# A change to a kernel

A Trainium2 kernel in raw Bass. Each change is traced through the code before it is run; then its result is given, and at the end why.

## The inputs

The reference program's inputs, by name, type and shape:

~~~text
x: float32 [4, 512, 512]
ctx_2048: float32 [4, 64, 512]
itok_Sx4_0_63: int32 [512, 4]
g_xattn: float32 [2]
g_ffn: float32 [2]
L0_xattn_desc_router: float32 [64, 512]
L0_xattn_W_q: float32 [512, 512]
L0_xattn_b_q: float32 [512]
L0_ffn_gate_w: float32 [32, 512]
L0_ffn_bias: float32 [32]
L0_ffn_w_gate: float32 [32, 256, 512]
L0_ffn_w_up: float32 [32, 256, 512]
L0_ffn_w_down: float32 [32, 512, 256]
L0_ffn_sg: float32 [256, 512]
L0_ffn_su: float32 [256, 512]
L0_ffn_sd: float32 [512, 256]
L1_ffn_router_w: float32 [8, 512]
L1_ffn_gate_w: float32 [8, 512, 352]
L1_ffn_up_w: float32 [8, 512, 352]
L1_ffn_down_w: float32 [8, 352, 512]
L1_ffn_s_gate_w: float32 [512, 704]
L1_ffn_s_gate_b: float32 [704]
L1_ffn_s_up_w: float32 [512, 704]
L1_ffn_s_up_b: float32 [704]
L1_ffn_s_down_w: float32 [704, 512]
L1_ffn_s_down_b: float32 [512]
~~~

## The kernel

This version passes the check below. Parts that the changes do not touch are left out, as marked.

~~~python
import numpy as np
import concourse.bass as bass
from concourse import mybir
from contextlib import ExitStack
F32 = mybir.dt.float32
I32 = mybir.dt.int32
U32 = mybir.dt.uint32
ALU = mybir.AluOpType
ACT = mybir.ActivationFunctionType
AX = mybir.AxisListType
T = 16
D = 512
E0, K0, I0, CAP = 32, 6, 256, 192
# ... lines 14 to 26 stand in the diff
    c[:, C_ID:C_ID + 128] = np.eye(128)
    c[:, C_U:C_U + 128] = (p[:, None] < p[None, :])
    c[:, C_ONE:C_ONE + 128] = 1.0
    c[:, C_IOTA:C_IOTA + 64] = np.arange(64)
    c[:, C_TOK:C_TOK + T] = p[:, None] + 128 * np.arange(T)
    c[:, C_TR:C_TR + T * K0] = TRASH0 + p[:, None] + 128 * np.arange(T * K0)
    allowed = np.arange(64)[None, :] <= (p[:, None] - 64)
    c[:, C_CM:C_CM + 64] = allowed * (32.0 ** -0.5)
# ... lines 35 to 40 stand in the diff
    l1[:, 0] = 2048 + np.arange(len(l1)) % 128
    return c, l0, l1
class Engine:
    def __init__(self, sem, chain=False):
        self.sem, self.count, self.todo, self.chain = sem, 0, [], chain
    def op(self, fn, *waits, sig=True):
        if self.chain and self.count:
            waits = (*waits, (self.sem, self.count))
        if sig:
            self.count += 1
        self.todo.append((fn, waits, (self.sem, 1) if sig else None))
        return (self.sem, self.count)
    def play(self, eng):
        seen = {}
        for fn, waits, sig in self.todo:
            for w in waits:
# ... lines 57 to 65 left out
class Landing:
    def __init__(self, sem):
        self.sem, self.count = sem, 0
    def dma(self, q, fn, *waits):
        self.count += 16
        q.todo.append((fn, waits, (self.sem, 16)))
        return (self.sem, self.count)
def program(nc, a, out):
    with ExitStack() as ctx:
        big = ctx.enter_context(nc.sbuf_tensor("big", [128, 53120], F32))
        PB = [ctx.enter_context(nc.psum_tensor(f"pb{i}", [128, 512], F32)) for i in range(8)]
        def sem(name):
            return ctx.enter_context(nc.semaphore(name))
        def land(name):
            return Landing(sem(name))
        pe, act, dve, pool, sp = (Engine(sem(n), n in ("s_act", "s_dve")) for n in ("s_pe", "s_act", "s_dve", "s_pool", "s_sp"))
        HN = nc.dram_tensor("hn_rows", [ROWS, D], F32, kind="Internal").ap()
        HN2 = nc.dram_tensor("hn2_rows", [ROWS, D], F32, kind="Internal").ap()
        ACC = nc.dram_tensor("acc_rows", [ROWS, D], F32, kind="Internal").ap()
        ACC2 = nc.dram_tensor("acc2_rows", [ROWS, D], F32, kind="Internal").ap()
        LIST0 = nc.dram_tensor("list0_rows", [TRASH0 + T * K0 * 128, 2], F32, kind="Internal").ap()
        LIST1 = nc.dram_tensor("list1_rows", [(E1 * 16 + 1) * 128, 2], F32, kind="Internal").ap()
        def S(off, *shape, p0=0, p1=128):
            n = int(np.prod(shape))
            v = big[p0:p1, off:off + n]
            if len(shape) == 2:
                v = v.rearrange("p (a b) -> p a b", a=shape[0])
            if len(shape) == 3:
                v = v.rearrange("p (a b c) -> p a b c", a=shape[0], b=shape[1])
            return v
        REST = E1 * WE1
        W1 = S(0, REST)
        def taker(start, end):
            at = [start]
# ... lines 100 to 107 left out
        CON = keep(NCONST)
        CTX = keep(4, D)
        TG, GVAL, IDS, WSL = keep(4), keep(4), keep(64), keep(64)
        ident = CON[:, C_ID:C_ID + 128]
        RING = keep.at[0]
        ring = taker(RING, 53120)
        WR = [ring(WE0) for _ in range(4)]
        YS = [ring(D, p1=HALF) for _ in range(4)]
        SW0 = WR[2]
        early = taker(RING + 3 * WE0, RING + 4 * WE0)
        WQ, DT, BQB = early(4, D), early(4, 64), early(4, 128)
# ... lines 119 to 125 stand in the diff
            c = {"XN": [one(D), one(D)], "HT": one(4, 512), "SC": one(4, 64)}
            r = one.at[0]
            one.at[0] += 1536
            c["WTS"], c["WTS2"], c["WT"] = S(r, 4, 64), S(r + 256, 4, 64), S(r + 512, D, p1=64)
# ... lines 130 to 134 left out
            c["ST"], c["MV"], c["RS"], c["R2"] = one(4, 6), one(4, 2), one(4), one(4)
            c["MX"], c["MI"] = one(4, 8), one(4, 8).bitcast(U32)
            c["P12"], c["IDF"] = one(4, 2), one(4, 8)
            c["WK"], c["DEN"], c["ADR"], c["VA"] = one(4, K0), one(4, 1), one(4, K0), one(4, K0)
# ... lines 139 to 169 stand in the diff
        l_r0 = land("l_r0")
        load(l_r0, act, RW0, a["rw0"])
        t_r0 = load(l_r0, act, BIA, a["bias"])
        t_sw = load(land("l_sw0"), sp, SW0, a["sw0"])
        load(l_init, sp, LIST0[0:TRASH0, :].rearrange("(a b) c -> a (b c)", a=64), a["l0"].rearrange("(a b) c -> a (b c)", a=64))
        load(l_init, sp, LIST1.rearrange("(a b) c -> a (b c)", a=E1 * 16 + 1), a["l1"].rearrange("(a b) c -> a (b c)", a=E1 * 16 + 1))
        for tab in (HN, HN2, ACC, ACC2):
            t_init = load(l_init, sp, tab[2048:ROWS, :], a["zero"])
        l_wr = [land(f"l_wr{i}") for i in range(4)]
        st = {}
        for e_ in range(2):
# ... lines 181 to 184 left out
        tk = {}
        def matrix():
            def mrows(e):
                for m in range(4):
                    for k in range(4):
                        i = e.matmul(PB[6][:, m * 64:(m + 1) * 64], WQ[:, k, m * 128:(m + 1) * 128], DT[:, k, :],
                                     start=(k == 0), stop=(k == 3))
                return i
            t_m = pe.op(mrows, t_w)
            t_bq = dve.op(lambda e: e.tensor_copy(BQB, BQ.unsqueeze(2).broadcast_to([128, 4, 128])), t_w)
            def cbrow(e):
                for k in range(4):
                    i = e.matmul(PB[7][:, 0:64], BQB[:, k, :], DT[:, k, :], start=(k == 0), stop=(k == 3))
                return i
            t_cb = pe.op(cbrow, t_bq, t_w)
            tk["early"] = t_cb
            yield 1
            tk["msb"] = act.op(lambda e: e.activation(MSB.rearrange("p a b -> p (a b)"), PB[6][:, 0:256], ACT.Copy), t_m)
            t = dve.op(lambda e: e.tensor_copy(ITF, ITI), t_it)
            TM = CH[3]["WTS"]
            yield 1
            for k in range(4):
                dst = NCB if k == 0 else TM
                t = dve.op(lambda e, k=k, dst=dst: e.tensor_tensor(dst, io4, ITF[:, :, k:k + 1].broadcast_to([128, 4, 64]), ALU.is_equal), t, t_con)
                if k:
                    t = dve.op(lambda e: e.tensor_tensor(NCB, NCB, TM, ALU.max), t)
                yield 1
            t = dve.op(lambda e: e.tensor_scalar(NCB, NCB, 1.0, 1e30, ALU.subtract, ALU.mult), t)
            t_cb = dve.op(lambda e: e.tensor_scalar(CB, PB[7][:, 0:64], QS, None, ALU.mult), t_cb)
            tk["ncb"] = dve.op(lambda e: e.tensor_tensor(NCB, NCB, CB.unsqueeze(1).broadcast_to([128, 4, 64]), ALU.add), t, t_cb)
            yield 1
        def rstd(RS, R2, var, t):
            t = dve.op(lambda e: e.tensor_scalar(R2, var, 1e-5, None, ALU.add), t)
            t = act.op(lambda e: e.activation(RS, R2, ACT.Ln), t)
            t = act.op(lambda e: e.activation(RS, RS, ACT.Exp, scale=-0.5), t)
            t = dve.op(lambda e: e.tensor_scalar(R2, R2, -0.5, None, ALU.mult), t)
            yield 1
            t = dve.op(lambda e: e.tensor_tensor(R2, R2, RS, ALU.mult), t)
            t = dve.op(lambda e: e.tensor_tensor(R2, R2, RS, ALU.mult), t)
            t = dve.op(lambda e: e.scalar_tensor_tensor(out=RS, in0=R2, scalar=1.5, in1=RS, op0=ALU.add, op1=ALU.mult), t)
            tk["rs"] = t
            yield 1
        def stats(c, xs, waits):
            n = len(xs)
            for i, x in enumerate(xs):
                dve.op(lambda e, i=i, x=x: e.bn_stats(c["ST"][:, i, :], x), *waits)
                t = dve.op(lambda e, i=i: e.bn_aggr(c["MV"][:, i, :], c["ST"][:, i, :]))
                yield 1
            yield from rstd(c["RS"][:, 0:n], c["R2"][:, 0:n], c["MV"][:, 0:n, 1], t)
        def norm(c, j, dst, x, *waits):
            return dve.op(lambda e: e.tensor_scalar(dst, x, c["MV"][:, j, 0:1], c["RS"][:, j:j + 1], ALU.subtract, ALU.mult), *waits)
        def flip(src, ps, *waits):
            def f(e):
# ... lines 238 to 244 stand in the diff
            return act.op(lambda e: e.activation(d, src, ACT.Copy), *waits)
        def back(dst_ps, w, rows, ht, tmp, p0, free0, free1, *waits):
            def f(e):
                for k in range(4):
                    r = e.matmul(p0[0:rows, :], w[:, k, :], ht[:, k, :], start=(k == 0), stop=(k == 3))
                return r
            t = pe.op(f, free0, *waits)
            t_m = t
            yield 1
            t = act.op(lambda e: e.activation(tmp[0:rows, :], p0[0:rows, :], ACT.Copy), t)
            t_c = t
            def g(e):
                for j in range(4):
                    r = e.transpose(dst_ps[:, j * rows:(j + 1) * rows], tmp[0:rows, j * 128:(j + 1) * 128], ident[0:rows, 0:rows])
                return r
            t = pe.op(g, t, free1)
            tk["back"] = (t_m, t_c, t)
            yield 1
        l_hn = [[land(f"l_hn{b}{j}") for j in range(2)] for b in range(4)]
        l_acc = [[land(f"l_as{b}{j}") for j in range(2)] for b in range(4)]
# ... lines 265 to 276 stand in the diff
            for j in range(4):
                t_n = norm(c, j, c["XN"][j % 2], xs[j], t_rs, *xf[j % 2])
                t_f = flip(c["XN"][j % 2], P[j % 2], t_n, free[j % 2])
                xf[j % 2] = [t_f]
# ... lines 281 to 285 left out
            t_sc = dve.op(lambda e: e.scalar_tensor_tensor(out=c["SC"], in0=P[1][:, 0:256].rearrange("p (a b) -> p a b", a=4), scalar=QS, in1=NCB, op0=ALU.mult, op1=ALU.add), t, tk["ncb"])
# ... lines 287 to 315 left out
            free = [t_wt, t_sc]
# ... lines 317 to 325 left out
            for j in range(4):
                t_n = norm(c, j, c["XN"][j % 2], xs[j], t_rs, *xf[j % 2])
# ... lines 328 to 335 left out
            t_ht = free[1]
            t_xn = xf
# ... lines 338 to 341 left out
            tl = t
# ... lines 343 to 358 left out
            dve.op(lambda e: e.reciprocal(EA, LN_), t)
            dve.op(lambda e: e.tensor_tensor(EA, EA, LG, ALU.mult))
            dve.op(lambda e: e.tensor_tensor(EA, EA, LN_, ALU.add))
            dve.op(lambda e: e.tensor_scalar(LG, EA, 0.5, None, ALU.mult))
# ... lines 363 to 370 stand in the diff
                    def f(e, m=m, q=q):
                        base = 1024 * q
                        for k in range(4):
                            r = e.matmul(P[q][:, :], SW0[:, base + k * 256 + m * 128:base + k * 256 + (m + 1) * 128], c["HT"][:, k, :], start=(k == 0), stop=(k == 3))
                        return r
                    t = pe.op(f, t_sw, t_ht, free[q])
                    if q == 0:
                        ts = act.op(lambda e: e.activation(c["SS"], P[0][:, :], ACT.Silu), t, t_ss)
# ... lines 379 to 381 left out
                t_ss = free[1]
# ... lines 383 to 385 left out
            for j in range(4):
# ... lines 387 to 393 left out
                free[j % 2] = dve.op(lambda e, j=j: e.scalar_tensor_tensor(out=c["XN"][j % 2], in0=P[j % 2][:, :], scalar=TG[:, 2:3], in1=xs[j], op0=ALU.mult, op1=ALU.add), t, *xf[j % 2])
                t_d = load(l_acc[b][j % 2], sp, ACC[i * 128:(i + 1) * 128, :], c["XN"][j % 2], free[j % 2])
                accs0.append(t_d)
                xf[j % 2] = [t_d]
# ... lines 398 to 404 stand in the diff
            for j in range(4):
                dve.op(lambda e, j=j: e.max(c["MX"][:, j, :], sel[:, j, :]), *t_sel)
                dve.op(lambda e, j=j: e.max_index(c["MI"][:, j, :], c["MX"][:, j, :], sel[:, j, :]))
                if j % 2:
# ... lines 409 to 414 left out
            def cnt(e):
# ... lines 416 to 419 left out
            dve.op(lambda e: e.tensor_tensor(TMv, OHv, val.unsqueeze(2).broadcast_to(sh), ALU.mult))
            dve.op(lambda e: e.tensor_reduce(WK, TMv, AX.X, ALU.add))
            dve.op(lambda e: e.tensor_reduce(DEN, WK, AX.X, ALU.add))
            yield 1
# ... lines 424 to 430 stand in the diff
                dve.op(lambda e: e.memset(cc[:, 0, :], 0.0))
            else:
                pv = CCx[:, b - 1, :].rearrange("p (t e) -> p t e", e=ne)
                dve.op(lambda e: e.tensor_copy(cc[:, 0, :], pv[:, 4, :]), t_ccx[b - 1])
# ... lines 435 to 437 left out
            tk["cnt"] = dve.op(lambda e: e.tensor_tensor(MS, cc[:, 0:4, :], P[0][:, 0:n].rearrange("p (t e) -> p t e", e=ne), ALU.add))
# ... lines 439 to 451 left out
            tk["route"] = t
            lists = LIST0 if layer == 0 else LIST1
            for j in range(4):
                for k in range(kk):
# ... lines 456 to 496 stand in the diff
            tc = []
            for h in range(2):
                s = (2 * e_ + h) % 4
                def f(e, s=s, h=h):
                    for k in range(4):
                        r = e.transpose(PB[h][:, k * HALF:(k + 1) * HALF], G[s][:, k * 128:(k + 1) * 128], ident[0:HALF, 0:HALF])
                    return r
                t = pe.op(f, tg_[h], pxt[h])
                g_free[s] = t
                src = PB[h][:, 0:4 * HALF].rearrange("p (k t) -> p k t", k=4)
                dst = XT[e_ % 2][:, :, h * HALF:(h + 1) * HALF]
                if h == 0:
                    t = act.op(lambda e, src=src, dst=dst: e.activation(dst, src, ACT.Copy), t, xt_free[e_ % 2])
                else:
                    t = dve.op(lambda e, src=src, dst=dst: e.tensor_copy(dst, src), t, xt_free[e_ % 2])
# ... lines 512 to 517 stand in the diff
            def f(e):
                for ps, base in ((pg, 0), (pu, 1024)):
                    for m in range(2):
                        for k in range(4):
# ... lines 522 to 526 left out
            ts = act.op(lambda e: e.activation(sl, pg[:, 0:2 * CAP], ACT.Silu), t, pgu[e_ % 2])
            td = dve.op(lambda e: e.tensor_tensor(inn, sl, pu[:, 0:2 * CAP], ALU.mult), ts, in_free[e_ % 2])
            pgu[e_ % 2] = td
            st[e_].append(td)
        def down(e_):
            nonlocal t_add
            td = st[e_][3]
            new = [None, None]
            for h in range(2):
# ... lines 536 to 547 left out
                new[h] = l_add[h].dma(pool, lambda e, s=s, h=h: e.indirect_dma_start(
                    ACC, bass.IndirectOffsetOnAxis(ap=IDI[0:HALF, 2 * e_ + h:2 * e_ + h + 1], axis=0), YS[s], None, compute_op=ALU.add),
                    ty, *t_add, t_ids, *t_acc_rows, t_init)
                ys_free[s] = new[h]
# ... lines 552 to 564 stand in the diff
                fetch(e_ + 2)
            down(e_)
            if e_ + 4 < E0:
                fetch_w(e_ + 4)
# ... lines 569 to 589 stand in the diff
            c = {"OH": late(4, 2 * E1), "TM": late(4, 2 * E1), "PR": late(4, E1), "MS": late(4, E1)}
            c["ST"], c["MV"], c["RS"], c["R2"] = late(4, 6), late(4, 2), late(4), late(4)
            c["MX"], c["MI"], c["IDF"] = late(4, 8), late(4, 8).bitcast(U32), late(4, 8)
            c["WK"], c["DEN"], c["ADR"], c["VA"] = late(4, K1), late(4, 1), late(4, K1), late(4, K1)
            c1.append(c)
        recs = [(late(4, K1, 2), late(4, K1).bitcast(I32)) for _ in range(4)]
        NB, NC, NTL = late(8), late(8), late(8)
# ... lines 597 to 665 stand in the diff
                    r = e.matmul(Q[k // 2][:, (k % 2) * 256:(k % 2 + 1) * 256], HC[:, k, :], BD[:, k, :], start=True, stop=True)
                return r
            t = pe.op(fs, t_h, t_bd, q_free[1])
            tl["s"] = t
            yield 1
            for q in range(2):
                src = Q[q][:, :].rearrange("p (g s) -> p g s", s=64)
                dve.op(lambda e, q=q, src=src: e.tensor_tensor(PP[:, 8 * q:8 * q + 8, :], src, mask_m, ALU.mult), t)
                t2 = dve.op(lambda e, q=q: e.tensor_tensor(PP[:, 8 * q:8 * q + 8, :], PP[:, 8 * q:8 * q + 8, :], mask_a, ALU.add))
                yield 1
            dve.op(lambda e: e.tensor_reduce(SMX, PP, AX.X, ALU.max))
# ... lines 677 to 686 stand in the diff
            yield 1
            def fp(e):
                for j in range(8):
                    r = e.transpose(Q[j // 4][:, (j % 4) * 128:(j % 4 + 1) * 128], PP[:, 2 * j:2 * j + 2, :].rearrange("p a b -> p (a b)"), ident)
# ... lines 691 to 693 left out
            for j in range(2):
                t_pt = act.op(lambda e, j=j: e.activation(PTt[:, 4 * j:4 * j + 4, :].rearrange("p a b -> p (a b)"), Q[j][:, :], ACT.Copy), t, tl.get("o"))
            yield 1
            def fo(e):
# ... lines 698 to 725 stand in the diff
            dve.op(lambda e: e.tensor_reduce(PRM, lgv, AX.X, ALU.max), t)
            t = dve.op(lambda e: e.tensor_tensor(PR, lgv, PRM.unsqueeze(2).broadcast_to([128, 4, E1]), ALU.subtract))
            t_q = t
            t = act.op(lambda e: e.activation(PR, PR, ACT.Exp), t)
# ... lines 730 to 739 left out
        def slots():
# ... lines 741 to 770 left out
            l_b = land("l_lb1")
            t = l_b.dma(pool, lambda e: e.indirect_dma_start(
                LB1, None, LIST1.rearrange("(a b) c -> a (b c)", b=128), bass.IndirectOffsetOnAxis(ap=BLI[0:NT, :], axis=0)), t, tk["list1"], t_init)
            LB1v = LB1.rearrange("p (a b) -> p a b", b=2)
# ... lines 775 to 792 stand in the diff
                un[0] += 1
                pg, pu = PB[2 * u], PB[2 * u + 1]
                for q, ps in ((0, pg), (1, pu)):
                    def f(e, m=m, w=w, q=q, ps=ps):
                        for k in range(4):
                            r = e.matmul(ps[0:w, :], SGU[:, q, k, m * 128:m * 128 + w], ht[:, k, :], start=(k == 0), stop=(k == 3))
                        return r
                    t = pe.op(f, t_sgu, tl[("ht", b)], ups[u], t_end0d, t_end0a)
# ... lines 801 to 811 stand in the diff
                        kp = 128 if k < 5 else 65
# ... lines 813 to 855 stand in the diff
        nt_free = [t_sh1] * 2
        ys_free = [t_sh1] * 3
# ... lines 858 to 868 stand in the diff
                for k in range(4):
# ... lines 870 to 876 stand in the diff
            pg, pu = PB[2 + 2 * (n % 2)], PB[3 + 2 * (n % 2)]
            def f(e):
                r0 = e.value_load(ETK[0:1, n:n + 1], min_val=0, max_val=7 * WE1)
                regs[n] = r0
# ... lines 881 to 886 left out
            ts = act.op(lambda e: e.activation(SL1[n % 2], pg[:, 0:I1], ACT.Silu), t, sl_free[n % 2])
            td = dve.op(lambda e: e.tensor_tensor(IN1[n % 2], SL1[n % 2], pu[:, 0:I1], ALU.mult), ts, inn_free[n % 2])
# ... lines 889 to 903 left out
        def down_1(n):
# ... lines 905 to 912 left out
            nt_free[n % 2] = t
            ty = act.op(lambda e: e.activation(YS1[n % 3], PB[6 + n % 2][:, :], ACT.Copy, scale=WSL[:, n:n + 1]), t, ys_free[n % 3], t_wsl1)
            p_y[n % 2] = ty
            t_add = l_add[0].dma(pool, lambda e: e.indirect_dma_start(
# ... lines 917 to 924 stand in the diff
            if n + 1 < NT:
                turn1(n + 1)
            if n + 2 < NT:
                fetch1(n + 2)
# ... lines 929 to 934 left out
        sp.op(lambda e: e.wait_ge(l_out.sem, l_out.count) or e, sig=False)
        @block.tensor
        def _(e):
            pe.play(e)
        @block.vector
        def _(e):
            dve.play(e)
        @block.scalar
        def _(e):
            act.play(e)
        @block.gpsimd
        def _(e):
            pool.play(e)
        @block.sync
        def _(e):
            sp.play(e)
def kernel(**inp):
# ... lines 952 to 962 left out
    we0 = np.concatenate([cols(sw(v["L0_ffn_w_gate"], 1, 2)), cols(sw(v["L0_ffn_w_up"], 1, 2)), cols(sw(v["L0_ffn_w_down"], 1, 2))], axis=-1)
    sw0 = np.concatenate([cols(v["L0_ffn_sg"].T), cols(v["L0_ffn_su"].T), cols(v["L0_ffn_sd"].T)], axis=-1)
    we1 = np.concatenate([cols(v["L1_ffn_gate_w"]), cols(v["L1_ffn_up_w"]), cols(v["L1_ffn_down_w"])], axis=-1)
    sd1 = np.zeros((768, D), np.float32)
    sd1[0:SI] = v["L1_ffn_s_down_w"]
    sd1[SI] = v["L1_ffn_s_down_b"]
    sb1 = np.zeros((2, 768), np.float32)
    sb1[0, 0:SI] = v["L1_ffn_s_gate_b"]
    sb1[1, 0:SI] = v["L1_ffn_s_up_b"]
    con, l0, l1 = constants()
# ... lines 973 to 995 left out
~~~

## The check

Each version is built for the chip and then run in the instruction-level simulator with its race detector on. The run must end, and the outputs must be finite and agree with the reference within bounds. A version can fail by a data race, a semaphore race, a deadlock, NaN or inf, wrong values, a read of memory that it has not written, or a refusal by the build. The simulator fills memory that was never written with NaN and refuses most reads of bytes that still belong to an earlier tile.

## Change 1, to the kernel above

~~~diff
--- before.py
+++ after.py
@@ -14,13 +14,16 @@
 HALF = CAP // 2
 E1, K1, I1, SI = 8, 2, 352, 704
 NT = 39
+DEL0, RATE0, LAG0, AUX = 10, 0.5, 2, 3
 WE0 = 3072
 WE1 = 4352
 ROWS = 2048 + 192
 TRASH0 = E0 * CAP
 C_ID, C_U, C_ONE, C_IOTA, C_TOK, C_TR, C_CM, C_CA, C_I39 = 0, 128, 256, 384, 448, 464, 560, 624, 688
 C_INV = 688 + NT * 8
-NCONST = C_INV + 128
+C_TK1 = C_INV + 128
+NCONST = C_TK1 + 16
+TILES = [0, 1, 2, 4, 5, 6, 8, 9, 10, 12, 13, 14, 3, 7, 11, 15]
 def constants():
     c = np.zeros((128, NCONST), np.float32)
     p = np.arange(128)
@@ -35,6 +38,7 @@
     c[:, C_CA:C_CA + 64] = np.where(allowed, 0.0, -10000.0)
     c[:, C_I39:C_I39 + NT * 8] = np.repeat(np.arange(NT), 8)
     c[:, C_INV:C_INV + 128] = 1.0 / 64
+    c[:, C_TK1:C_TK1 + 16] = p[:, None] + 128 * np.array(TILES)
     l0 = np.zeros((TRASH0, 2), np.float32)
     l0[:, 0] = 2048 + np.arange(TRASH0) % CAP
     l1 = np.zeros(((E1 * 16 + 1) * 128, 2), np.float32)
@@ -119,7 +123,7 @@
         one = taker(0, REST)
         X = one(T, D)
         MSB, NCB, RW0, BIA = one(4, 64), one(4, 64), one(4, E0), one(E0)
-        BQ, CB, ITF, CC = one(4), one(64), one(4, 4), one(4, 5 * E0)
+        BQ, CB, ITF, CC = one(4), ring(64), one(4, 4), one(4, 5 * E0)
         ITI = one(4, 4).bitcast(I32)
         CH = []
         for b in range(4):
@@ -139,31 +143,38 @@
             c["REC"], c["ADI"] = one(4, K0, 2), one(4, K0).bitcast(I32)
             CH.append(c)
         two = taker(0, T * D)
-        G = [two(D, p1=HALF) for _ in range(4)]
+        G = [one(D, p1=HALF), one(D, p1=HALF), two(D, p1=HALF), two(D, p1=HALF)]
         XT = [two(4, CAP) for _ in range(2)]
         IN0 = [two(2, CAP) for _ in range(2)]
         SL0 = [two(2, CAP) for _ in range(2)]
-        LB = two(HALF, 2, p1=64)
+        LB = ring(HALF, 2, p1=64)
         block = ctx.enter_context(nc.Block())
         l_con, l_w, l_x = land("l_con"), land("l_w"), [land(f"l_x{i}") for i in range(4)]
         l_init = land("l_init")
         def load(l, q, dst, src, *waits):
             return l.dma(q, lambda e: e.dma_start(dst, src), *waits)
         def merge(*chains):
-            live, n = list(chains), 0
+            live, n = [[d, r, ch, 0.0] for d, r, ch in chains], 0
             while live:
-                for ch in list(live):
-                    if n >= ch[0] and next(ch[1], None) is None:
-                        live.remove(ch)
+                for c in list(live):
+                    if n < c[0]:
+                        continue
+                    c[3] += c[1]
+                    while c[3] >= 1:
+                        c[3] -= 1
+                        if next(c[2], None) is None:
+                            live.remove(c)
+                            break
                 n += 1
         l_it = land("l_it")
-        t_con = load(land("l_con0"), act, CON, a["con"])
-        load(l_w, act, WQ, a["wq"].rearrange("(k p) d -> p k d", p=128))
+        t_gv = load(land("l_gv"), act, GVAL, a["g"])
+        t_id = load(land("l_id"), act, CON[:, 0:128], a["con"][:, 0:128])
+        load(l_w, act, DT, a["descT"])
+        load(l_w, act, BQ, a["bq"])
+        t_w = load(l_w, act, WQ, a["wq"].rearrange("(k p) d -> p k d", p=128))
+        t_con = load(land("l_con0"), act, CON[:, 128:NCONST], a["con"][:, 128:NCONST])
         for b in range(4):
             load(l_x[b], sp, X[:, 4 * b:4 * b + 4, :], a["x"][b].rearrange("(t p) d -> p t d", p=128))
-        load(l_w, act, DT, a["descT"])
-        t_w = load(l_w, act, BQ, a["bq"])
-        t_gv = load(land("l_gv"), act, GVAL, a["g"])
         t_it = load(l_it, act, ITI, a["itok"].rearrange("(t p) k -> p t k", p=128))
         load(l_con, act, CTX[0:64], a["ctx"].rearrange("b s d -> s b d"))
         t_ctx = load(l_con, act, CTX[64:128], a["ctx"].rearrange("b s d -> s b d"))
@@ -238,7 +249,7 @@
                 for k in range(4):
                     r = e.transpose(ps[:, k * 128:(k + 1) * 128], src[:, k * 128:(k + 1) * 128], ident)
                 return r
-            return pe.op(f, t_con, *waits)
+            return pe.op(f, t_id, *waits)
         def evac(j, dst, ps, *waits):
             src = ps[:, :].rearrange("p (k t) -> p k t", k=4)
             d = dst[:, :, j * 128:(j + 1) * 128]
@@ -265,12 +276,12 @@
         l_sc = land("l_sc0")
         t_cc = [None] * 4
         t_end = [None] * 4
-        rows0, accs0 = [], []
+        rows0, accs0, done = [], [], {}
         def chain0(b):
             c = CH[b]
             P = [PB[2 * b], PB[2 * b + 1]]
             xs = [X[:, 4 * b + j, :] for j in range(4)]
-            free = [tk["ncb"] if b == 3 else None, tk["ncb"] if b == 3 else None]
+            free = [tk["ncb"], tk["ncb"]] if b == 3 else [None, None]
             xf = [[], []]
             yield from stats(c, xs, [(l_x[b].sem, 16)])
             t_rs = tk["rs"]
@@ -363,8 +374,13 @@
             t = dve.op(lambda e: e.tensor_tensor(BS, LG, BIA.unsqueeze(1).broadcast_to([128, 4, E0]), ALU.add))
             yield 1
             yield from route(c, b, E0, K0, BS, LG, TG[:, 2:3], 1.5, [t_c, t_q, t_lg], P, CC, t_cc, 0)
-            t_route = tk["cnt"]
-            t_ss = tk["route"]
+            done[b] = (tk["cnt"], tk["route"], t_ht, t_xn)
+            yield 1
+        def shared0(b):
+            c = CH[b]
+            P = [PB[2 * b], PB[2 * b + 1]]
+            xs = [X[:, 4 * b + j, :] for j in range(4)]
+            t_route, t_ss, t_ht, t_xn = done[b]
             free = [t_route, t_route]
             for m in range(2):
                 for q in range(2):
@@ -398,7 +414,7 @@
             t_end[b] = (t, free[1])
             yield 1
         def route(c, b, ne, kk, sel, val, wscale, factor, t_sel, P, CCx, t_ccx, layer):
-            n = 4 * ne
+            n, tok = 4 * ne, C_TOK if layer == 0 else C_TK1
             OHv = c["OH"].rearrange("p t (k e) -> p t k e", k=kk)
             TMv = c["TM"].rearrange("p t (k e) -> p t k e", k=kk)
             IDX, WK, DEN, ADR, VA, REC, ADI, MS = (c[x] for x in ("IDF", "WK", "DEN", "ADR", "VA", "REC", "ADI", "MS"))
@@ -424,7 +440,7 @@
             dve.op(lambda e: e.reciprocal(DEN, DEN))
             dve.op(lambda e: e.tensor_scalar(DEN, DEN, wscale, factor, ALU.mult, ALU.mult), t_tg)
             dve.op(lambda e: e.tensor_tensor(REC[:, :, :, 1], WK, DEN.broadcast_to([128, 4, kk]), ALU.mult))
-            t_rec = dve.op(lambda e: e.tensor_copy(REC[:, :, :, 0], CON[:, C_TOK + 4 * b:C_TOK + 4 * b + 4].unsqueeze(2).broadcast_to([128, 4, kk])))
+            t_rec = dve.op(lambda e: e.tensor_copy(REC[:, :, :, 0], CON[:, tok + 4 * b:tok + 4 * b + 4].unsqueeze(2).broadcast_to([128, 4, kk])))
             yield 1
             cc = CCx[:, b, :].rearrange("p (t e) -> p t e", e=ne)
             if b == 0:
@@ -456,41 +472,17 @@
                     tk[f"list{layer}"] = (l_sc if layer == 0 else l_sc1).dma(pool, lambda e, j=j, k=k: e.indirect_dma_start(
                         lists, bass.IndirectOffsetOnAxis(ap=ADI[:, j, k:k + 1], axis=0), REC[:, j, k, :], None), t, t_rec, t_init)
             yield 1
-        m = matrix()
-        for _ in m:
-            pass
-        merge(*[(10 * b, chain0(b)) for b in range(4)])
-        t_sh0 = (pe.sem, pe.count)
-        t_shd = (dve.sem, dve.count)
-        t_list0 = tk["list0"]
-        t_acc_rows, t_rows0 = accs0, rows0
         l_lb = land("l_lb")
-        t_lb = load(l_lb, sp, LB.rearrange("p a b -> p (a b)"), LIST0[0:TRASH0, :].rearrange("(a b) c -> a (b c)", a=64), t_list0, t_shd, *t_acc_rows)
-        def fl(e):
-            e.transpose(PB[6][0:HALF, 0:64], LB[:, :, 0], ident[0:64, 0:64])
-            return e.transpose(PB[6][0:HALF, 64:128], LB[:, :, 1], ident[0:64, 0:64])
-        t_fl = pe.op(fl, t_lb, t_shd)
+        l_g = [land(f"l_g{i}") for i in range(4)]
         IDI = IDS.bitcast(I32)
-        t_ids = dve.op(lambda e: e.tensor_copy(IDI[0:HALF, :], PB[6][0:HALF, 0:64]), t_fl)
-        t_wsl = dve.op(lambda e: e.tensor_copy(WSL[0:HALF, :], PB[6][0:HALF, 64:128]), t_fl)
-        l_g = [land(f"l_g{i}") for i in range(4)]
-        l_add = [land("l_add0"), land("l_add1")]
-        wr_free = [None, None, t_sh0, tk["early"]]
-        g_free = [t_shd] * 4
-        ys_free = [t_shd] * 4
-        in_free = [t_shd, t_shd]
-        t_add = [None, None]
-        pxt, pgu, pyy = [t_shd] * 2, [t_shd] * 2, [t_shd, t_wsl]
-        xt_free = [None, None]
-        def fetch_w(e_):
-            st[e_] = [load(l_wr[e_ % 4], sp, WR[e_ % 4], a["we0"][e_], wr_free[e_ % 4])]
+        MN = [S(17408 + 512 * i, D) for i in range(4)]
         def fetch(e_):
             tg_ = []
             for h in range(2):
                 s = (2 * e_ + h) % 4
                 tg_.append(l_g[s].dma(pool, lambda e, s=s, h=h: e.indirect_dma_start(
                     G[s], None, HN, bass.IndirectOffsetOnAxis(ap=IDI[0:HALF, 2 * e_ + h:2 * e_ + h + 1], axis=0)),
-                    t_ids, g_free[s], *t_rows0, t_init))
+                    tk["ids"], g_free[s], *rows0, t_init))
             st[e_].append(tg_)
         def turn(e_):
             t_wr, tg_ = st[e_]
@@ -512,6 +504,53 @@
                 pxt[h] = t
                 tc.append(t)
             st[e_].append(tc)
+        def shareds():
+            for b in range(4):
+                while b not in done:
+                    yield 1
+                yield from shared0(b)
+        g_free, pxt, xt_free = [None] * 4, [None, None], [None, None]
+        def entry():
+            while len(done) < 4:
+                yield 1
+            t_lb = l_lb.dma(pool, lambda e: e.dma_start(
+                LB.rearrange("p a b -> p (a b)"), LIST0[0:TRASH0, :].rearrange("(a b) c -> a (b c)", a=64)), tk["list0"], t_init)
+            while t_end[1] is None:
+                yield 1
+            t = t_end[1][1]
+            for i in range(4):
+                t = pe.op(lambda e, i=i: e.matmul(PB[1][:, :], CON[0:64, C_INV:C_INV + 128], CTX[0:64, i, :], start=True, stop=True), t_ctx, t)
+                yield 1
+                t = dve.op(lambda e, i=i: e.tensor_scalar(MN[i], PB[1][:, :], TG[:, 1:2], None, ALU.mult), t, *accs0)
+                yield 1
+            def fl(e):
+                e.transpose(PB[0][0:HALF, 0:64], LB[:, :, 0], ident[0:64, 0:64])
+                return e.transpose(PB[0][0:HALF, 64:128], LB[:, :, 1], ident[0:64, 0:64])
+            t_fl = pe.op(fl, t_lb, t)
+            yield 1
+            tk["ids"] = dve.op(lambda e: e.tensor_copy(IDI[0:HALF, :], PB[0][0:HALF, 0:64]), t_fl)
+            tk["wsl"] = dve.op(lambda e: e.tensor_copy(WSL[0:HALF, :], PB[0][0:HALF, 64:128]), t_fl)
+            pxt[0] = pxt[1] = tk["wsl"]
+            xt_free[0] = xt_free[1] = g_free[2] = g_free[3] = t_end[1][1]
+            fetch(0)
+            fetch(1)
+            for _ in range(LAG0):
+                yield 1
+            turn(0)
+            yield 1
+        merge((0, 1, matrix()), *[(DEL0 * b, 1, chain0(b)) for b in range(4)], (0, RATE0, shareds()), (0, 1, entry()))
+        t_sh0 = (pe.sem, pe.count)
+        t_shd = (dve.sem, dve.count)
+        t_acc_rows, t_rows0 = accs0, rows0
+        t_ids, t_wsl = tk["ids"], tk["wsl"]
+        l_add = [land("l_add0"), land("l_add1")]
+        wr_free = [None, None, t_sh0, tk["early"]]
+        ys_free = [t_shd] * 4
+        in_free = [t_shd, t_shd]
+        t_add = [None, None]
+        pgu, pyy = [t_shd] * 2, [t_shd, t_shd]
+        def fetch_w(e_):
+            st[e_] = [load(l_wr[e_ % 4], sp, WR[e_ % 4], a["we0"][e_], wr_free[e_ % 4])]
         def up(e_):
             t_wr, tg_, tc = st[e_]
             pg, pu = PB[2 + 2 * (e_ % 2)], PB[3 + 2 * (e_ % 2)]
@@ -552,13 +591,19 @@
             t_add = new
             wr_free[e_ % 4] = t
             in_free[e_ % 2] = t
+        SGU = S(29184, 2, 4, SI)
+        l_sgu, l_w1 = land("l_sgu"), land("l_w1")
+        def w1_part(e0, e1, *waits):
+            return load(l_w1, act, S(e0 * WE1, e1 - e0, WE1), a["we1"][e0:e1].rearrange("e p n -> p e n"), *waits)
         fetch_w(2)
         fetch_w(3)
-        fetch(0)
-        fetch(1)
-        turn(0)
         for e_ in range(E0):
             up(e_)
+            if e_ == 8:
+                load(l_sgu, act, SGU[:, 0, :, :], a["sg1"].rearrange("(k p) n -> p k n", p=128), t_sh0, t_shd, *t_acc_rows)
+                t_sgu = load(l_sgu, act, SGU[:, 1, :, :], a["su1"].rearrange("(k p) n -> p k n", p=128))
+            if e_ == 14:
+                w1_part(1, 3, t_sh0, t_shd, *t_rows0)
             if e_ + 1 < E0:
                 turn(e_ + 1)
             if e_ + 2 < E0:
@@ -569,21 +614,17 @@
         t_end0 = (pe.sem, pe.count)
         t_end0d = (dve.sem, dve.count)
         t_end0a = (act.sem, act.count)
-        xr = [S(8704, 4, D), S(30464, 4, D)]
-        htr = [S(10752, 4, 512), S(32512, 4, 512)]
-        BD, BDV = S(12800, 4, 4 * 64), S(13824, 8, 64)
-        PP, PTt = S(14336, 16, 64), S(15360, 8, 128)
-        HC, MN = S(16384, 4, 128), S(16896, 512)
-        I1v = [S(17408, 6, D), S(27392, 6, D)]
-        XC = [S(20480, D), S(20992, D)]
-        SGU = S(21760, 2, 4, SI)
+        htr = [S(21760, 4, 512), S(26112, 4, 512)]
+        BD, BDV = S(13056, 4, 4 * 64), S(14080, 8, 64)
+        PP, PTt, HC = S(14592, 16, 64), S(15616, 8, 128), S(16640, 4, 128)
+        XC = [S(28160, D), S(28672, D)]
         late = taker(RING, 53120)
+        xr = [S(19456, 4, D), S(23808, 4, D), S(19456, 4, D), late(4, D)]
         SWD = late(6, D)
         SS1 = [late(D) for _ in range(2)]
         AC1 = [late(D) for _ in range(2)]
         RW1, SB1, CC1 = late(4, E1), late(12), late(4, 5 * E1)
         LB1 = late(256, p1=NT)
-        TT1 = late(D, p1=8)
         SMX, SSM, PRM, PRS = late(16), late(16), late(4), late(4)
         c1 = []
         for b in range(2):
@@ -597,69 +638,66 @@
         NI = late(8).bitcast(I32)
         CMP, ETF, ETK, BLF = late(NT, 8), late(NT), late(NT).bitcast(I32), late(NT)
         BLI = late(1).bitcast(I32)
-        l_w1 = land("l_w1")
-        load(l_w1, sp, S(0, 2, WE1), a["we1"][0:2].rearrange("e p n -> p e n"), t_end0, t_end0d, t_end0a)
-        l_s1 = land("l_s1")
-        load(l_s1, act, RW1, a["rw1"], t_end0, *t_add)
-        t_s1 = load(l_s1, act, SB1, a["sb1"])
-        l_sgu = land("l_sgu")
-        load(l_sgu, act, SGU[:, 0, :, :], a["sg1"].rearrange("(k p) n -> p k n", p=128), t_end0, t_end0d)
-        t_sgu = load(l_sgu, act, SGU[:, 1, :, :], a["su1"].rearrange("(k p) n -> p k n", p=128))
-        t_swd = load(land("l_swd"), act, SWD, a["sd1"].rearrange("(k p) n -> p k n", p=128))
-        l_xb = [land(f"l_xb{i}") for i in range(2)]
+        G1 = [late(512) for _ in range(2)]
+        XT1 = [late(4, 128) for _ in range(2)]
+        TT1 = S(late.at[0] - 1024, D, p1=8)
+        inter = S(late.at[0], 6, D)
+        SL1 = [late(I1) for _ in range(2)]
+        IN1 = [late(I1) for _ in range(2)]
+        NT1 = [late(3, 128) for _ in range(2)]
+        YS1 = [late(512) for _ in range(3)]
+        l_xb = [land(f"l_xb{i}") for i in range(4)]
         l_sc1 = land("l_sc1")
         mask_m = CON[:, C_CM:C_CM + 64].unsqueeze(1).broadcast_to([128, 8, 64])
         mask_a = CON[:, C_CA:C_CA + 64].unsqueeze(1).broadcast_to([128, 8, 64])
         Q = [PB[6], PB[7]]
-        x_free = [[t_end0, t_end0d, t_end0a, *t_add], [t_end0, t_end0d, t_end0a, *t_add]]
+        t_xload = {}
+        def load_x(b, *waits):
+            for j in range(4):
+                i = TILES[4 * b + j]
+                t_xload[b] = load(l_xb[b], sp, xr[b][:, j, :], ACC[i * 128:(i + 1) * 128, :], *waits)
+        end0 = [t_end0, t_end0d, t_end0a, *t_add]
+        load_x(0, *end0)
+        l_s1 = land("l_s1")
+        load(l_s1, sp, RW1, a["rw1"])
+        t_s1 = load(l_s1, sp, SB1, a["sb1"])
+        load_x(1)
+        load_x(3)
+        t_swd = load(land("l_swd"), sp, SWD, a["sd1"].rearrange("(k p) n -> p k n", p=128))
+        w1_part(0, 1, *end0)
         ht_free = [None, None]
-        z1 = dve.op(lambda e: e.memset(BD, 0.0), *x_free[0])
+        z1 = dve.op(lambda e: e.memset(BD, 0.0), *end0)
         z2 = dve.op(lambda e: e.memset(BDV, 0.0))
-        t_one = None
-        for q in range(2):
-            t_one = dve.op(lambda e, q=q: e.memset(I1v[q][64:65, 5, :], 1.0), *x_free[0])
+        t_one = dve.op(lambda e: e.memset(inter[64:65, 5, :], 1.0))
         l_h2 = [land("l_h20"), land("l_h21")]
         rows1, accs1 = [], []
         xc_free = [[], []]
         q_free = [t_end0a, t_end0d]
         t_cc1 = [None] * 4
         tl = {}
-        t_xload = {}
-        def load_x(b):
-            t_xload[b] = load(l_xb[b % 2], sp, xr[b % 2], ACC[b * 512:(b + 1) * 512, :].rearrange("(t p) d -> p t d", p=128), *x_free[b % 2])
-        def pre1(b):
-            c = c1[b % 2]
-            x = xr[b % 2]
-            xs = [x[:, j, :] for j in range(4)]
-            if b < 2:
-                load_x(b)
+        def attend(b):
+            x, c = xr[3][:, b, :], c1[1]
             def fc(e):
                 for k in range(4):
                     r = e.transpose(Q[0][:, k * 64:(k + 1) * 64], CTX[0:64, b, k * 128:(k + 1) * 128], ident[0:64, 0:64])
                 return r
             t = pe.op(fc, q_free[0])
-            t_mean = pe.op(lambda e: e.matmul(Q[1][:, :], CON[0:64, C_INV:C_INV + 128], CTX[0:64, b, :], start=True, stop=True), q_free[1])
-            t_bdv = None
             for q in range(2):
                 src = CTX[64 * q:64 * q + 64, b, :].rearrange("p (a c d) -> p a c d", c=2, d=32)[:, :, q, :]
-                dve.op(lambda e, q=q, src=src: e.tensor_copy(BDV[64 * q:64 * q + 64, :, 32 * q:32 * q + 32], src), tl.get("o"))
+                t_bdv = dve.op(lambda e, q=q, src=src: e.tensor_copy(BDV[64 * q:64 * q + 64, :, 32 * q:32 * q + 32], src), tl.get("o"))
             yield 1
             for r in range(4):
                 src = Q[0][32 * r:32 * r + 32, 0:256].rearrange("p (k s) -> p k s", k=4)
                 dst = BD[32 * r:32 * r + 32, :, 64 * r:64 * r + 64]
                 t_bd = act.op(lambda e, src=src, dst=dst: e.activation(dst, src, ACT.Copy), t, z1, tl.get("s"))
             q_free[0] = t_bd
-            q_free[1] = dve.op(lambda e: e.tensor_scalar(MN, Q[1][:, :], TG[:, 1:2], None, ALU.mult), t_mean)
-            yield 1
-            yield from stats(c, [xs[3]], [t_xload[b]])
-            t_n = norm(c, 0, XC[0], xs[3], tk["rs"], *xc_free[0])
+            yield 1
+            yield from stats(c, [x], [t_xload[3]])
+            t_n = norm(c, 0, XC[0], x, tk["rs"], *xc_free[0])
             t_f = flip(XC[0], Q[0], t_n, q_free[0])
             xc_free[0] = [t_f]
-            for j in range(2):
-                dve.op(lambda e, j=j: e.tensor_tensor(xs[j], xs[j], MN, ALU.add))
             yield 1
             t_h = act.op(lambda e: e.activation(HC.rearrange("p a b -> p (a b)"), Q[0][:, :], ACT.Copy), t_f)
-            t = dve.op(lambda e: e.tensor_tensor(xs[2], xs[2], MN, ALU.add))
             yield 1
             def fs(e):
                 for k in range(4):
@@ -677,10 +715,6 @@
             t = dve.op(lambda e: e.tensor_tensor(PP, PP, SMX.unsqueeze(2).broadcast_to([128, 16, 64]), ALU.subtract))
             t = act.op(lambda e: e.activation(PP.rearrange("p a b -> p (a b)"), PP.rearrange("p a b -> p (a b)"), ACT.Exp), t)
             yield 1
-            for j in range(3):
-                dve.op(lambda e, j=j: e.bn_stats(c["ST"][:, j, :], xs[j]))
-                dve.op(lambda e, j=j: e.bn_aggr(c["MV"][:, j, :], c["ST"][:, j, :]))
-                yield 1
             dve.op(lambda e: e.tensor_reduce(SSM, PP, AX.X, ALU.add), t)
             dve.op(lambda e: e.reciprocal(SSM, SSM))
             t = dve.op(lambda e: e.tensor_tensor(PP, PP, SSM.unsqueeze(2).broadcast_to([128, 16, 64]), ALU.mult))
@@ -698,28 +732,37 @@
                 for j in range(8):
                     r = e.matmul(Q[0][:, j * 64:(j + 1) * 64], PTt[:, j, :], BDV[:, j, :], start=True, stop=True)
                 return r
-            t = pe.op(fo, t_pt, z2, (dve.sem, dve.count))
+            t = pe.op(fo, t_pt, z2, t_bdv)
             tl["o"] = t
             yield 1
-            q_free[0] = dve.op(lambda e: e.scalar_tensor_tensor(out=xs[3], in0=Q[0][:, :], scalar=TG[:, 1:2], in1=xs[3], op0=ALU.mult, op1=ALU.add), t)
+            q_free[0] = dve.op(lambda e: e.scalar_tensor_tensor(out=x, in0=Q[0][:, :], scalar=TG[:, 1:2], in1=x, op0=ALU.mult, op1=ALU.add), t)
             q_free[1] = t_pt
-            dve.op(lambda e: e.bn_stats(c["ST"][:, 3, :], xs[3]))
-            t = dve.op(lambda e: e.bn_aggr(c["MV"][:, 3, :], c["ST"][:, 3, :]))
-            yield 1
-            yield from rstd(c["RS"], c["R2"], c["MV"][:, :, 1], t)
+            yield 1
+        def pre1(b):
+            c = c1[b % 2]
+            ids = TILES[4 * b:4 * b + 4]
+            xs = [xr[b][:, j, :] for j in range(4)]
+            if b < 3:
+                for j in range(4):
+                    dve.op(lambda e, j=j: e.tensor_tensor(xs[j], xs[j], MN[ids[j] // 4], ALU.add), t_xload[b])
+                    if j % 2:
+                        yield 1
+            yield from stats(c, xs, [])
             t_rs = tk["rs"]
             for j in range(4):
                 t_n = norm(c, j, XC[j % 2], xs[j], t_rs, *xc_free[j % 2])
                 t_f = flip(XC[j % 2], Q[j % 2], t_n, q_free[j % 2])
-                i = 4 * b + j
+                i = ids[j]
                 t_d = load(l_h2[j % 2], sp, HN2[i * 128:(i + 1) * 128, :], XC[j % 2], t_n)
                 rows1.append(t_d)
                 xc_free[j % 2] = [t_f, t_d]
                 yield 1
                 q_free[j % 2] = evac(j, htr[b % 2], Q[j % 2], t_f, ht_free[b % 2])
                 yield 1
-            tl[("ht", b)] = q_free[1]
-            yield from back(Q[1], RW1, E1, htr[b % 2], TT1, Q[0], q_free[0], q_free[1], t_s1, *q_free)
+            t_e = q_free[1]
+            t_h = [q_free[0], q_free[1]]
+            tl[("ht", b)] = t_e
+            yield from back(Q[1], RW1, E1, htr[b % 2], TT1, Q[0], q_free[0], q_free[1], t_s1, *t_h)
             t_m, t_c, t = tk["back"]
             PR = c["PR"]
             lgv = Q[1][:, 0:4 * E1].rearrange("p (t e) -> p t e", e=E1)
@@ -775,18 +818,23 @@
             def fl1(e):
                 e.transpose(Q[0][:, 0:NT], LB1v[:, :, 0], ident[0:NT, 0:NT])
                 return e.transpose(Q[0][:, 64:64 + NT], LB1v[:, :, 1], ident[0:NT, 0:NT])
-            tk["fl1"] = (fl1, t)
+            t = pe.op(fl1, t, q_free[0])
+            yield 1
+            tk["ids1"] = dve.op(lambda e: e.tensor_copy(IDI[:, 0:NT], Q[0][:, 0:NT]), t)
+            tk["wsl1"] = dve.op(lambda e: e.tensor_copy(WSL[:, 0:NT], Q[0][:, 64:64 + NT]), t)
+            fetch1(0)
+            fetch1(1)
             yield 1
         NM = 6
         ups = [None, None]
         ss_free = [None, None]
-        int_free = [t_one, t_one]
+        int_free = [t_one]
         ac_free = [[], []]
         py = [None, None]
         un = [0]
         l_ac1 = [land("l_ac10"), land("l_ac11")]
         def shared1(b):
-            ht, inter = htr[b % 2], I1v[b % 2]
+            ht = htr[b % 2]
             for m in range(NM):
                 w = 128 if m < 5 else 64
                 u = un[0] % 2
@@ -801,11 +849,12 @@
                     if q == 0:
                         ts = act.op(lambda e, u=u, pg=pg, w=w, m=m: e.activation(SS1[u][0:w, :], pg[0:w, :], ACT.Silu, bias=SB1[0:w, m:m + 1]), t, ss_free[u], t_s1)
                     yield 1
-                td = dve.op(lambda e, u=u, pu=pu, m=m, w=w: e.scalar_tensor_tensor(out=inter[0:w, m, :], in0=pu[0:w, :], scalar=SB1[0:w, 6 + m:7 + m], in1=SS1[u][0:w, :], op0=ALU.add, op1=ALU.mult), t, ts, int_free[b % 2])
+                td = dve.op(lambda e, u=u, pu=pu, m=m, w=w: e.scalar_tensor_tensor(out=inter[0:w, m, :], in0=pu[0:w, :], scalar=SB1[0:w, 6 + m:7 + m], in1=SS1[u][0:w, :], op0=ALU.add, op1=ALU.mult), t, ts, int_free[0])
                 ups[u] = td
                 ss_free[u] = td
             ht_free[b % 2] = t
-            tk["up_end"] = t
+            if b == 3:
+                tk["up_end"] = t
             for j in range(4):
                 def f(e, j=j):
                     for k in range(6):
@@ -813,43 +862,42 @@
                         r = e.matmul(PB[4 + j % 2][:, :], inter[0:kp, k, j * 128:(j + 1) * 128], SWD[0:kp, k, :], start=(k == 0), stop=(k == 5))
                     return r
                 t = pe.op(f, td, py[j % 2], t_swd, t_end0d, t_end0a)
-                i = 4 * b + j
-                py[j % 2] = dve.op(lambda e, j=j: e.scalar_tensor_tensor(out=AC1[j % 2], in0=PB[4 + j % 2][:, :], scalar=TG[:, 3:4], in1=xr[b % 2][:, j, :], op0=ALU.mult, op1=ALU.add), t, *ac_free[j % 2])
+                i = TILES[4 * b + j]
+                py[j % 2] = dve.op(lambda e, j=j: e.scalar_tensor_tensor(out=AC1[j % 2], in0=PB[4 + j % 2][:, :], scalar=TG[:, 3:4], in1=xr[b][:, j, :], op0=ALU.mult, op1=ALU.add), t, *ac_free[j % 2])
                 t_d = load(l_ac1[j % 2], sp, ACC2[i * 128:(i + 1) * 128, :], AC1[j % 2], py[j % 2])
                 accs1.append(t_d)
                 ac_free[j % 2] = [t_d]
                 yield 1
-            int_free[b % 2] = t
-            x_free[b % 2] = [py[1]]
-            if b + 2 < 4:
-                load_x(b + 2)
-            yield 1
-        def w1_part(e0, e1, *waits):
-            return load(l_w1, sp, S(e0 * WE1, e1 - e0, WE1), a["we1"][e0:e1].rearrange("e p n -> p e n"), *waits)
-        merge((0, pre1(0)))
-        for b in range(3):
-            merge((0, shared1(b)), (0, pre1(b + 1)))
-        s3 = shared1(3)
-        w1_part(2, 5, (pe.sem, pe.count), (dve.sem, dve.count), (act.sem, act.count), *rows1)
-        merge((0, s3), (0, slots()))
-        w1_part(5, 6, tk["up_end"])
-        fl1, t = tk["fl1"]
-        t_fl1 = pe.op(fl1, t, q_free[0])
-        IDI = IDS.bitcast(I32)
-        t_ids1 = dve.op(lambda e: e.tensor_copy(IDI[:, 0:NT], Q[0][:, 0:NT]), t_fl1)
-        t_wsl1 = dve.op(lambda e: e.tensor_copy(WSL[:, 0:NT], Q[0][:, 64:64 + NT]), t_fl1)
-        t_etk = tk["et"]
+            int_free[0] = t
+            if b == 0:
+                load_x(2, py[1])
+            yield 1
+        g1_free = [None, None]
+        st1 = {}
+        def fetch1(n):
+            st1[n] = [l_g[n % 2].dma(pool, lambda e: e.indirect_dma_start(
+                G1[n % 2], None, HN2, bass.IndirectOffsetOnAxis(ap=IDI[:, n:n + 1], axis=0)), tk["ids1"], g1_free[n % 2], *rows1)]
+        def aux():
+            for ch in (pre1(0), pre1(1), attend(0), attend(1), pre1(2), attend(2), attend(3), pre1(3), slots()):
+                yield from ch
+        side = aux()
+        for b in range(4):
+            while ("ht", b) not in tl:
+                next(side)
+            if b == 3:
+                w1_part(3, 6, (pe.sem, pe.count), (dve.sem, dve.count), (act.sem, act.count), *rows1)
+            for _ in shared1(b):
+                for _ in range(AUX):
+                    next(side, None)
+                if b == 3 and "up_end" in tk and not tk.get("w67"):
+                    tk["w67"] = w1_part(6, 8, tk["up_end"], *rows1)
+        for _ in side:
+            pass
+        t_ids1, t_wsl1, t_etk = tk["ids1"], tk["wsl1"], tk["et"]
         t_sh1 = (pe.sem, pe.count)
         t_sh1d = (dve.sem, dve.count)
         t_acc2, t_rows1 = accs1, rows1
-        t_w1 = w1_part(6, 8, t_sh1, t_sh1d)
-        G1 = [late(512) for _ in range(2)]
-        XT1 = [late(4, 128) for _ in range(2)]
-        SL1 = [late(I1) for _ in range(2)]
-        IN1 = [late(I1) for _ in range(2)]
-        NT1 = [late(3, 128) for _ in range(2)]
-        YS1 = [late(512) for _ in range(3)]
-        g_free = [t_sh1] * 2
+        t_w1 = tk["w67"]
         xt_free = [t_sh1] * 2
         sl_free = [t_sh1] * 2
         inn_free = [t_sh1] * 2
@@ -858,11 +906,8 @@
         p_xt, p_it = t_sh1d, t_sh1d
         p_gu = [t_sh1d] * 2
         p_y = [t_sh1d] * 2
-        st = {}
+        st = st1
         t_add = None
-        def fetch1(n):
-            st[n] = [l_g[n % 2].dma(pool, lambda e: e.indirect_dma_start(
-                G1[n % 2], None, HN2, bass.IndirectOffsetOnAxis(ap=IDI[:, n:n + 1], axis=0)), t_ids1, g_free[n % 2], *t_rows1)]
         def turn1(n):
             nonlocal p_xt
             def f(e):
@@ -870,7 +915,7 @@
                     r = e.transpose(PB[0][:, k * 128:(k + 1) * 128], G1[n % 2][:, k * 128:(k + 1) * 128], ident)
                 return r
             t = pe.op(f, st[n][0], p_xt)
-            g_free[n % 2] = t
+            g1_free[n % 2] = t
             p_xt = act.op(lambda e: e.activation(XT1[n % 2].rearrange("p a b -> p (a b)"), PB[0][:, :], ACT.Copy), t, xt_free[n % 2])
             st[n].append(p_xt)
         def up1(n, reg):
@@ -917,8 +962,6 @@
                 ACC2, bass.IndirectOffsetOnAxis(ap=IDI[:, n:n + 1], axis=0), YS1[n % 3], None, compute_op=ALU.add), ty, t_add, *t_acc2)
             ys_free[n % 3] = t_add
         regs = {}
-        fetch1(0)
-        fetch1(1)
         turn1(0)
         for n in range(NT):
             up1(n, None)
~~~

### Trace

1. Inventory in diff order.
   - Constants: `NCONST` grows by 16 (`C_TK1`, `TILES`), and the pacing constants are new.
   - `CB` and `LB` move to `ring`. `G[0]` and `G[1]` move to `one`; `G[2]` and `G[3]` stay in `two`.
   - `merge` gets rates. The loads are reordered, and `CON` is split over `t_id` and `t_con`. `flip` waits for `t_id`.
   - `chain0` is split into `chain0` and `shared0`. `route` picks its token column by layer.
   - `entry()` computes `MN`, the ids, two fetches and `turn(0)` inside the merge, in PB[0] and PB[1].
   - `SGU` moves to 29184 and is loaded at `e_ == 8`. `w1_part(1, 3)` is issued at `e_ == 14`.
   - Layer 1 gets new `xr`, `htr`, `XC`, a single `inter`, `attend`, `aux`, and `fetch1` inside `slots`.

2. Ring space, in words. `CON` is 1128 + 16 = 1144. With CTX 2048 and 4+4+64+64 the kept part is 3328, so if `keep` starts at REST = 34816, RING = 38144. Four WR of 3072 reach 50432, YS reaches 52480, `CB` 52544 and `LB` 52736. The limit is 53120, so 384 words (1536 bytes) remain. It fits.

3. `late` from 38144: xr[3] 2048, SWD 3072, SS1 and AC1 2048, RW1/SB1/CC1/LB1 460, SMX to PRS 40, c1 712, recs 96, NB/NC/NTL 24, NI to BLI 438, G1 1024, XT1 1024, then SL1/IN1/NT1/YS1 3712. The sum is 14698 of 14976, leaving 278 words (1112 bytes) for allocations in unprinted lines. `inter` needs 3072 inside the 3712 it aliases. No refusal is visible.

4. Does the split of `CON` leave a read uncovered? `ident` is columns 0:128, which `t_id` covers. The mean matmul reads `C_INV` and waits for `t_ctx, t`. Here `t` is `t_end[1][1]`, a DVE count after the matrix op that waited for `t_con`, and each DVE op also waits for its predecessor. The order is transitive. `t_w` is still the third load on `l_w`, so 48 means that DT, BQ and WQ have all landed.

5. Trace order of the merge. `matrix` has 7 yields, so `tk["ncb"]` exists at n = 6. Chain 0 spends 6 steps in `stats` before its first norm, then the j loop before `t_sc`. Chain 3 starts at n = 30 and reads `tk["ncb"]` then. Names exist before use. `shared0` reads `xf`, whose definition there would be in unprinted lines 383 to 385; nothing is concluded from that.

6. `G[2]`, `G[3]` and XT[0..1] take words 0 to 2560, on X of batches 0 and 1. Their `g_free` and `xt_free` are `t_end[1][1]`, the last DVE read of chain 1, and `shareds` runs batch 0 before batch 1. Closed for the printed DVE readers of X. PB[0] and PB[1] are covered by the same count, then by `pxt = tk["wsl"]`.

7. `MN` is 17408 to 19456. The base of `one` before the chains: 8192+256+256+128+32+4+16+640+16 = 9540. Each chain takes at least XN 1024 + HT 2048 + SC 256 + 1536 = 4864, plus ST..R2 40, MX/MI 64, P12/IDF 40, WK..VA 76, REC/ADI 72, which makes 5156. Chain 1 therefore ends at 19852 or later, and its REC and ADI, the last 72 words, lie above 19456. XN stores are waited through `*accs0`, HT reads through `t_end[1]`. `MN` holds.

8. Where are `G[0]` and `G[1]`? They are taken from `one` after all four chains. The start is at least 9540 + 4*5156 = 30164; unprinted allocations can only push it up. The end must stay at or below REST = 34816. Both buffers lie inside [30164, 34816), on partitions 0 to 95.

9. Where is `SGU`? `S(29184, 2, 4, SI)` is 2*4*704 = 5632 words, ending at 34816 on 128 partitions. The interval [29184, 34816) contains every possible place of `G[0]` and `G[1]`. The two halves meet at 32000, and together they cover everything.

10. Are the lifetimes apart? `s = (2 * e_ + h) % 4` gives slots 0 and 1 for every even expert up to 30. `load(l_sgu, act, SGU[:, 0, :, :], ..., t_sh0, t_shd, *t_acc_rows)` is issued after `up(8)`.
    - First trip: `fetch(0)` fills G[0] and G[1], and `turn(0)` reads them inside the merge, before `t_sh0`.
    - Middle trip: at `e_ = 8` the SGU load is queued on ACT. Then come `turn(9)` and `fetch(10)`, which gathers into G[0] and G[1] on the Pool queue, waiting for `tk["ids"]`, `g_free[s]` (the transpose of `turn(8)`), `rows0` and `t_init`.
    - Last use: `fetch(30)` and `turn(30)`.

11. Does any wait order the SGU DMA against the gather of expert 10? The SGU load waits for counts fixed at the end of the merge. It follows ACT's Silu of `up(8)` in issue order, which orders it against expert 8 at most. The gather of expert 10 does not wait for `l_sgu`, and the SGU load does not wait for `l_g`. They sit on different queues, and the Trainium skill's page "DMA: Bandwidth & Descriptors" says that nothing orders DMAs across the engines except a completion semaphore. Both write the same bytes. The PE transpose in `turn(10)` also reads G[0] with no wait for `l_sgu`. The overlap is unordered at every even expert from 10 on.

12. Could taking G from a different start save it? `one.at[0] += 1536` only advances, and the printed `one(...)` calls for `G[0]` and `G[1]` come after it. Only a backward reset in unprinted lines 130 to 134 could, and nothing printed suggests one.

13. The other early load: `w1_part(1, 3)` covers 4352 to 13056. `two` ends at 1024+1536+768+768 = 4096, and MN starts at 17408, so it touches no live buffer. Its waits cover chain 0's HT (PE), XN (`rows0` and, through the earlier ACT-queued SGU load, `t_acc_rows`).

14. Layer 1 ranges: BD to HC 13056 to 17152, MN to 19456, xr[0] to 21504, htr[0] 21760 to 23808, xr[1] to 25856, htr[1] 26112 to 28160, XC to 29184, then SGU. They are disjoint. xr[2] shares xr[0], and `load_x(2, py[1])` follows the last reader of batch 0. No earlier fault appears here.

15. Weighing: space, names and the merge stage hold on the printed lines. The overlap of SGU with G[0] and G[1] is fixed by arithmetic, and the accesses have no ordering wait. The detector should meet two unordered DMA writes, or a DMA write against the PE read, in the layer 0 expert loop near expert 10. Wrong gathered rows or wrong gate weights would only be the later consequence. The forecast is a data race.

Verdict before the run: it fails with a data race (chance of passing: 6 in 100).

### Result

The version failed with a data race.

~~~text
RaceCondition: Single-core race (core 0)
WRITE(big) without proper synchronization with prior op WRITE(big) that updates l_g0 to 96, but this WRITE only waited on l_g0 >= 80. Both are SDMA packets (numbered per (queue, engine) ring, over the whole run, in the order their producers registered them): prior is packets on SWDGE queue 0 (qPoolDynamic) engines 0,1,2,3,4,5,6,7,8,9,10,11,12,13,14,15 (#133 on engine 0); current is packets on HWDGE queue of Activation (qActDynamicHW) engines 0,1,2,3,4,5,6,7,8,9,10,11,12,13,14,15 (#12 on engine 0): different DMA queues, and nothing but a waited semaphore orders packets across queues. Remedy: wa [cut]
Prior Instruction I-10310 :  PL DMACopy out=[dt.float32@big_set+33236:[[53120, 96], [1, 512]]] in=[dt.float32@hn_rows_set:[[512, 2240], [1, 512]], dt.int32@big_set+38036:[[53120, 96], [1, 1]], R[Pool_last_index_10308]] queue=qPoolDynamic mode=Copy oob_is_err=True cce_op=AluOpType.bypass single_packet=False ant_dge_precooked=False  update:S[l_g0]+=16
Current Instruction I-8827 : ACT DMACopy out=[dt.float32@big_set+32000:[[53120, 128], [704, 4], [1, 704]]] in=[dt.float32@in_su1_set:[[704, 128], [90112, 4], [1, 704]]] queue=qActDynamicHW mode=Copy oob_is_err=True cce_op=AluOpType.bypass single_packet=False ant_dge_precooked=True  update:S[l_sgu]+=16
~~~

## Trying a fix

Steps 8 to 11 found this fault. `l_g0` reaching 96 is the sixth gather into `G[0]`, for expert 10, at 33236 on qPoolDynamic; the ACT load writes `SGU` from 32000 to 34816. The repair must supply disjoint bytes. 13056 to 14080 lies between early weights and `MN`, preserving the early `SGU` load.

~~~diff
--- before.py
+++ after.py
@@ -144,5 +144,5 @@
             CH.append(c)
         two = taker(0, T * D)
-        G = [one(D, p1=HALF), one(D, p1=HALF), two(D, p1=HALF), two(D, p1=HALF)]
+        G = [S(13056, D, p1=HALF), S(13568, D, p1=HALF), two(D, p1=HALF), two(D, p1=HALF)]
         XT = [two(4, CAP) for _ in range(2)]
         IN0 = [two(2, CAP) for _ in range(2)]
~~~

Both gather buffers now miss `SGU`, `MN`, `two` and `w1_part(1, 3)`, so the reported pair is gone. The new bytes were scratch of chain 0. `fetch(0)` waits for `tk["ids"]`, a DVE count after `t_end[1][1]` and after the list scatters, which closes that reuse; `BD` and `BDV` take the bytes only after `end0`. The remaining risk is an access in a left-out line, or a later fault that this one hid. A pass is likely. Chance of passing: 79 in 100.

The patched version passed the check.

The run confirms that the move clears the race and that no later fault stops the check; the patched version was not run on a chip. The patch cures the fault: the buffers no longer share bytes, no wait is added, and both early loads stay. It gives up the placement of `G[0]` and `G[1]` in `one`. The forecast's "`BD` and `BDV` take the bytes" is wrong: `BDV` starts at 14080. Its "must supply disjoint bytes" holds only if the early load is kept: an SGU load that waited for the transposes of `turn(30)` would also be ordered, but late. Words 19456 to 20480 would likely serve too.

## Why change 1 failed

The deciding rule is the one that step 11 takes from the Trainium skill's DMA page: only a waited semaphore orders DMAs of different queues. In the passing kernel `G` lay in the low words taken by `two`, and the SGU load waited for `t_end0, t_end0d`, after the last gather and its transposes. A chip is harmed too (not run): token rows or shared up weights get overwritten.

The trace in hindsight. The forecast was right. Steps 8 to 11 decided it: the bounds on `G`, the range of SGU, and no wait between the load issued at `e_ == 8` and the gather of expert 10. Step 10 quotes the `SGU[:, 0, :, :]` load, but its half ends at 32000, below `G[0]`; the pair named is the `SGU[:, 1, :, :]` load. For the same reason step 15's "wrong gate weights" is false: the bytes shared with `G[0]` and `G[1]` hold the up weights from `su1`. Steps 7, 8 and 12 rested on left-out allocations. The address 33236 settles them: four equal chains from 9540 take 5924 words each, 768 more than the printed 5156, so the left-out lines move the base forward on balance, and chain 1 ends at 21388, beyond `MN`. The patched version's pass supports, in the simulator, steps 2, 3, 6 and 13 on space and early loads.

To carry over. When a weight load is moved ahead of a phase's end, compare its word range with every buffer that phase still writes or reads. Where they overlap, look for a wait that covers the last use, not the one current at issue. If a buffer's start is hidden, bound it from both sides.
